# A change to a kernel

A Trainium2 kernel in raw Bass. Each change is traced through the code before it is run; then its result is given, and at the end why.

## The inputs

From the reference program:

~~~python
kernel_name = 'mk_decoder_postln_d2_seqx_r8_79bf08'
~~~

The reference program's inputs, by name, type and shape:

~~~text
x: float32 [16, 128, 256]
ctx_2048: float32 [16, 128, 256]
fside_S2_0: float32 [128]
L0_attn_w_attn: float32 [768, 256]
L0_attn_b_attn: float32 [768]
L0_attn_w_proj: float32 [256, 256]
L0_attn_b_proj: float32 [256]
L0_xattn_ssm_kernel: float32 [16, 256]
L0_xattn_D: float32 [16]
L0_ffn_W_g: float32 [1024, 256]
L0_ffn_W_u: float32 [1024, 256]
L0_ffn_W_d: float32 [256, 1024]
L1_attn_W_in: float32 [256, 1288]
L1_attn_conv_w: float32 [4, 768]
L1_attn_conv_b: float32 [768]
L1_attn_dt_bias: float32 [8]
L1_attn_A_log: float32 [8]
L1_attn_D: float32 [8]
L1_attn_norm_scale: float32 [512]
L1_attn_W_out: float32 [512, 256]
L1_xattn_k: float32 [16, 256]
L1_ffn_w_gate: float32 [1024, 256]
L1_ffn_w_up: float32 [1024, 256]
L1_ffn_w_down: float32 [256, 1024]
~~~

## The kernel

This version passes the check below. Parts that the changes do not touch are left out, as marked.

~~~python
from contextlib import ExitStack
import numpy as np
import concourse.bass as bass
from concourse import mybir
F32 = mybir.dt.float32
BF16 = mybir.dt.bfloat16
ALU = mybir.AluOpType
ACT = mybir.ActivationFunctionType
AX = mybir.AxisListType
P = 128
B, S, D = 16, 128, 256
C = D // P
# ... lines 13 to 16 left out
FF = 1024
FC = FF // P
ROUND = 12582912.0
def upto(eng, sem, value):
    if not (isinstance(value, int) and value <= 0):
        eng.wait_ge(sem, value)
# ... lines 23 to 25 left out
def pipeline(eng, depth, step, n=B):
    first = depth + 1 + (depth + 1) % 2
    for a in range(first):
        step([a - lag if a >= lag else None for lag in range(depth)], a % 2)
    with eng.Fori(0, (n - first) // 2) as i:
        for k in range(2):
            step([2 * i + (first + k - lag) for lag in range(depth)], k)
    for a in range(n, n + depth - 1):
        step([a - lag if a - lag < n else None for lag in range(depth)], a % 2)
def items(eng, item, n=B):
    pipeline(eng, 1, lambda t, k: item(t[0], k), n)
class Chip:
    def __init__(self, nc):
        self.nc = nc
        self.whole = ExitStack()
        self.scope = self.whole
        self.sems = []
    def sb(self, name, shape, dt=F32):
        return self.scope.enter_context(self.nc.sbuf_tensor(name, shape, dt))
    def bank(self, name, dt=F32):
        return self.scope.enter_context(self.nc.psum_tensor(name, [P, 2048 // (4 if dt == F32 else 2)], dt))
    def sem(self, name):
        handle = self.nc.alloc_semaphore(name=name)
        self.sems.append(handle)
        return handle
def tok(b):
    return bass.ts(b, S)
def attention(ch, T, d):
# ... lines 54 to 73 left out
    Y = [ch.sb(f"at_y{k}", [P, D]) for k in range(2)]
    XN = [ch.sb(f"at_xn{k}", [P, D]) for k in range(2)]
    MX = [ch.sb(f"at_mx{k}", [P, H0]) for k in range(2)]
    RC = [ch.sb(f"at_rc{k}", [P, H0]) for k in range(2)]
    ST = [ch.sb(f"at_st{k}", [P, 6]) for k in range(2)]
    MV = [ch.sb(f"at_mv{k}", [P, 2]) for k in range(2)]
    VE = [ch.sb(f"at_ve{k}", [P, 1]) for k in range(2)]
    RS = [ch.sb(f"at_rs{k}", [P, 1]) for k in range(2)]
    bQK, bV, bS0, bS1, bP0, bP1, bCT, bO = [ch.bank(f"at_b{i}") for i in range(8)]
    bS, bPT = [bS0, bS1], [bP0, bP1]
    weights_in, xT_in = ch.sem("at_weights_in"), [ch.sem(f"at_xT_in{k}") for k in range(2)]
    consts = ch.sem("at_consts")
# ... lines 86 to 88 left out
    k_spread, scored, max_made, shifted, exped = (ch.sem(f"at_{n}") for n in ("k_spread", "scored", "max_made", "shifted", "exped"))
    p_turned, p_kept, ctx_made, ctx_kept, ctx_back = (ch.sem(f"at_{n}") for n in ("p_turned", "p_kept", "ctx_made", "ctx_kept", "ctx_back"))
    sum_inv, normed, cn_turned, cn_kept, projected = (ch.sem(f"at_{n}") for n in ("sum_inv", "normed", "cn_turned", "cn_kept", "projected"))
    res_ready, summed, stats1, stats2, eps_added, rstd, ln_done = (ch.sem(f"at_{n}") for n in ("res_ready", "summed", "stats1", "stats2", "eps_added", "rstd", "ln_done"))
    x_turned, x_kept = ch.sem("at_x_turned"), ch.sem("at_x_kept")
    X, XT, ident, identb = T["X"], T["XT"], T["ident"], T["identb"]
    with nc.Block() as block:
        @block.sync
        def _(sp):
            def load(a, k):
                upto(sp, v_made, a - 1)
                sp.dma_start(XTb[k][:, :, :], d["xT"][:, :, tok(a)]).then_inc(xT_in[k], 16)
# ... lines 101 to 255 left out
        def _(dve):
# ... lines 257 to 268 left out
            def step(t, k):
# ... lines 270 to 278 left out
                if e is not None:
                    dve.wait_ge(ctx_back, e + 1)
                    cb = bO[:, :].rearrange("p (h e) -> p h e", h=H0)
# ... lines 282 to 308 left out
            def step(t, k):
                a, b, c, e, f = t
                q = 1 - k
                if e is not None:
                    if isinstance(e, int) and e == 0:
                        pool.wait_ge(weights_in, 48)
                    nc.gpsimd.tensor_tensor(XR[q][:, :], X[:, e, :], bp[:, :], ALU.add).then_inc(res_ready, 1)
                if a is not None:
                    pool.wait_ge(qk_kept, a + 1)
                    upto(pool, scored, 4 * a - 4)
                    for g in range(2):
                        m = nc.gpsimd.tensor_tensor(KBD[k][:, g, :, :], QK[k][:, 2 + g, :].unsqueeze(1).broadcast_to([P, G0, S]),
                                                    hmask[:, :].unsqueeze(2).broadcast_to([P, G0, S]), ALU.mult)
                    m.then_inc(k_spread, 1)
                if e is not None:
                    inv_std(pool, nc, T, MV[q], VE[q], RS[q], T["eps5"], stats2, eps_added, rstd, e)
# ... lines 325 to 331 left out
def inv_std(pool, nc, T, mv, ve, rs, eps, stats, eps_added, rstd, b):
    pool.wait_ge(stats, b + 1)
    nc.gpsimd.tensor_tensor(ve[:, :], mv[:, 1:2], eps[:, :], ALU.add).then_inc(eps_added, 1)
    pool.wait_ge(eps_added, b + 1)
    nc.gpsimd.tensor_tensor(rs[:, :], ve[:, :], T["mhalf"][:, :], ALU.pow).then_inc(rstd, 1)
def norm(dve, nc, y, xn, mv, rs, rstd, ln_done, b):
    dve.wait_ge(rstd, b + 1)
    nc.vector.tensor_scalar(xn, y[:, :], mv[:, 0:1], rs[:, :], ALU.subtract, ALU.mult).then_inc(ln_done, 1)
def mixer(ch, T, d, name, toep, skip):
# ... lines 341 to 344 left out
    bY = [[[ch.bank(f"{name}_y{k}{c}{h}") for h in range(2)] for c in range(C)] for k in range(2)]
    diag_done = ch.sem(f"{name}_diag_done")
    t_here, kv_made, conved, multed, reduced = (ch.sem(f"{name}_{n}") for n in ("t_here", "kv_made", "conved", "multed", "reduced"))
    MIX, CTXT, XT = T["MIX"], T["CTXT"], T["XT"]
# ... lines 349 to 388 left out
                    m = nc.vector.scalar_tensor_tensor(toep[:, h, 0:P], T["ident"][:, :], T["mixD"][:, h:h + 1],
                                                       toep[:, h, 0:P], ALU.mult, ALU.add)
# ... lines 391 to 404 left out
class Chain:
    def __init__(self, eng, sem, n):
        self.eng, self.sem, self.n = eng, sem, n
    def start(self, item):
        self.item, self.j = item, 0
    def __call__(self, instruction, wait=True):
        instruction.then_inc(self.sem, 1)
        self.j += 1
        if wait:
            self.eng.wait_ge(self.sem, self.n * self.item + self.j)
def ffn0(ch, T, d):
    nc = ch.nc
    def two(name, shape, dt=F32):
        return [ch.sb(f"f0_{name}{k}", shape, dt) for k in range(2)]
    XN = two("xn", [P, D])
    XA, Y, Z, Q, QT = two("xa", [P, C, S]), two("y", [P, D]), two("z", [P, D]), two("q", [P, D], BF16), two("qt", [P, C, S], BF16)
    SL, PM, Y2 = two("sl", [P, FF]), two("pm", [P, FF]), two("y2", [P, D])
    PMT = ch.sb("f0_pmt", [P, FC, S])
    ST, MV, VE, RS = two("st", [P, 6]), two("mv", [P, 2]), two("ve", [P, 1]), two("rs", [P, 1])
    ST2, MV2, VE2, RS2 = two("st2", [P, 6]), two("mv2", [P, 2]), two("ve2", [P, 1]), two("rs2", [P, 1])
    ST3, MV3, VE3, RS3 = two("st3", [P, 6]), two("mv3", [P, 2]), two("ve3", [P, 1]), two("rs3", [P, 1])
    SC, INV = two("sc", [P, 1]), two("inv", [P, 1])
    bTX, bG0, bG1, bU0, bU1, bDN, bXT = [ch.bank(f"f0_b{i}") for i in range(7)]
# ... lines 428 to 433 left out
    X, XT, MIX, ident, identb, wgu, wd = (T[n] for n in ("X", "XT", "MIX", "ident", "identb", "wgu0", "wd0"))
    with nc.Block() as block:
# ... lines 436 to 445 left out
        def _(pe):
            def step(t, k):
# ... lines 448 to 467 left out
                if b is not None:
                    pe.wait_ge(s["q_kept"], b + 1)
                    for bank, made, off in ((bG, "g_made", 0), (bU, "u_made", FF)):
                        for n in range(2):
# ... lines 472 to 479 left out
                            m.then_inc(s[made], 1)
                if f is not None:
# ... lines 482 to 485 left out
                    m.then_inc(s["x_turned"], 1)
# ... lines 487 to 496 left out
        def _(act):
            def step(t, q):
                y, a, b, c, e, f = t
                k = 1 - q
                if b is not None:
                    act.wait_ge(s["q_turned"], b + 1)
                    nc.scalar.copy(QT[q][:, :, :], bQT[:, 0:D].rearrange("p (c s) -> p c s", c=C)).then_inc(s["q_kept"], 1)
                if b is not None:
                    for n in range(2):
                        act.wait_ge(s["g_made"], 2 * b + n + 1)
                        nc.scalar.activation(SL[q][:, bass.ts(n, 512)], bG[n][:, :], ACT.Silu,
                                             scale=INV[q][:, :]).then_inc(s["silu_made"], 1)
                if y is not None:
                    upto(act, s["mix_turned"], y - 1)
                    nc.scalar.copy(XA[q][:, :, :], MIX[:, :, tok(y)]).then_inc(s["mix_in"], 1)
                if f is not None:
                    act.wait_ge(s["x_turned"], f + 1)
                    nc.scalar.copy(XT[:, :, tok(f)], bXT[:, 0:D].rearrange("p (c s) -> p c s", c=C)).then_inc(s["x_kept"], 1)
                    nc.scalar.copy(X[:, f, :], XN[k][:, :]).then_inc(s["xn_free"], 1)
                if c is not None:
                    for n in range(2):
                        act.wait_ge(s["p_turned"], 2 * c + n + 1)
                        nc.scalar.copy(PMT[:, 4 * n:4 * n + 4, :], bG[n][:, :].rearrange("p (r s) -> p r s", r=4)).then_inc(s["p_kept"], 1)
            pipeline(act, 6, step)
        @block.vector
        def _(dve):
            dve.sem_inc(s["xn_free"], 2)
            quant = Chain(dve, s["quant"], 5)
            def gate(c, k, n):
                dve.wait_ge(s["silu_made"], 2 * c + n + 1)
                dve.wait_ge(s["u_made"], 2 * c + n + 1)
                nc.vector.scalar_tensor_tensor(PM[k][:, bass.ts(n, 512)], bU[n][:, :], INV[k][:, :], SL[k][:, bass.ts(n, 512)],
                                               ALU.mult, ALU.mult).then_inc(s["p_made"], 1)
            def step(t, k):
# ... lines 531 to 534 left out
                if a is not None:
                    dve.wait_ge(s["mix_turned"], a + 1)
                    nc.vector.tensor_tensor(Y[k][:, :], bTX[:, 0:D], X[:, a, :], ALU.add).then_inc(s["summed"], 1)
                if a is not None:
                    dve.wait_ge(s["summed"], a + 1)
                    nc.vector.bn_stats(ST[k][:, :], Y[k][:, :]).then_inc(s["stats1"], 1)
                    held(dve, s["stats1"], a + 1, T["dve_passed"])
                    nc.vector.bn_aggr(MV[k][:, :], ST[k][:, :]).then_inc(s["stats2"], 1)
                if c is not None:
                    gate(c, k, 1)
                if f is not None:
                    dve.wait_ge(s["xn_free"], f + 1)
                    norm(dve, nc, Y2[k], XN[k][:, :], MV3[k], RS3[k], s["rstd3"], s["normed3"], f)
                if a is not None:
                    norm(dve, nc, Y[k], X[:, a, :], MV[k], RS[k], s["rstd"], s["normed"], a)
                    held(dve, s["normed"], a + 1, T["dve_passed"])
                    nc.vector.bn_stats(ST2[k][:, :], X[:, a, :]).then_inc(s["stats21"], 1)
                    held(dve, s["stats21"], a + 1, T["dve_passed"])
                    nc.vector.bn_aggr(MV2[k][:, :], ST2[k][:, :]).then_inc(s["stats22"], 1)
                if e is not None:
                    dve.wait_ge(s["downed"], e + 1)
                    nc.vector.tensor_tensor(Y2[q][:, :], bDN[:, 0:D], X[:, e, :], ALU.add).then_inc(s["down_free"], 1)
                    dve.wait_ge(s["down_free"], e + 1)
                    nc.vector.bn_stats(ST3[q][:, :], Y2[q][:, :]).then_inc(s["stats31"], 1)
                if a is not None:
                    quant.start(a)
                    dve.wait_ge(s["rstd2"], a + 1)
                    quant(nc.vector.tensor_scalar(Z[k][:, :], X[:, a, :], MV2[k][:, 0:1], RS2[k][:, :], ALU.subtract, ALU.mult), wait=False)
                if e is not None:
                    held(dve, s["stats31"], e + 1, T["dve_passed"])
                    nc.vector.bn_aggr(MV3[q][:, :], ST3[q][:, :]).then_inc(s["stats3"], 1)
                if a is not None:
                    dve.wait_ge(s["quant"], 5 * a + 1)
                    quant(nc.vector.tensor_reduce(INV[k][:, :], Z[k][:, :], op=ALU.max, axis=AX.X, apply_absolute_value=True))
                    quant(nc.vector.tensor_scalar(INV[k][:, :], INV[k][:, :], 1.0 / 127, None, ALU.mult))
                    quant(nc.vector.reciprocal(SC[k][:, :], INV[k][:, :]))
                    quant(nc.vector.tensor_scalar(Z[k][:, :], Z[k][:, :], SC[k][:, :], 127.0, ALU.mult, ALU.min))
                    nc.vector.tensor_scalar(Z[k][:, :], Z[k][:, :], -128.0, ROUND, ALU.max, ALU.add).then_inc(s["shifted"], 1)
                    dve.wait_ge(s["shifted"], a + 1)
                    nc.vector.tensor_scalar(Q[k][:, :], Z[k][:, :], ROUND, None, ALU.subtract).then_inc(s["q_made"], 1)
            pipeline(dve, 5, step)
        @block.gpsimd
        def _(pool):
            def step(t, k):
                a, b, c, e, f = t
                q = 1 - k
                if a is not None:
                    inv_std(pool, nc, T, MV[k], VE[k], RS[k], T["eps5"], s["stats2"], s["eps_added"], s["rstd"], a)
                    inv_std(pool, nc, T, MV2[k], VE2[k], RS2[k], T["eps8"], s["stats22"], s["eps_added2"], s["rstd2"], a)
                if e is not None:
                    inv_std(pool, nc, T, MV3[q], VE3[q], RS3[q], T["eps5"], s["stats3"], s["eps_added3"], s["rstd3"], e)
            pipeline(pool, 5, step)
NH, HP = 8, 64
DI = NH * HP
CC = (DI + 2 * P) // P
def late_tiles(ch, T):
    for n, shape in (("win", [P, C, DI + CC * P]), ("wout", [P, 4, D]), ("ns", [P, 4]), ("cw", [P, CC, 4]), ("cb", [P, CC]), ("dcol", [P, 4]),
                     ("wdt", [P, C, NH]), ("dt_bias", [P, NH]), ("a_log", [P, NH])):
        T[n] = ch.sb(n + "_late", shape)
# ... lines 594 to 869 stand in the diff
            nc.gpsimd.memset(unrnd[:, :], -ROUND)
            nc.gpsimd.memset(allones[:, :], 1.0).then_inc(consts, 1)
# ... lines 872 to 904 stand in the diff
        return [ch.sb(f"f1_{name}{k}", shape, dt) for k in range(2)]
    bo, had = ch.sb("f1_bo", [P, P]), ch.sb("f1_had", [P, 2, 2 * P])
    grp, bias, rnd, unrnd = ch.sb("f1_grp", [P, P]), ch.sb("f1_bias", [P, 1]), ch.sb("f1_rnd", [P, 1]), ch.sb("f1_unrnd", [P, 1])
    XA, CT, E, Y = two("xa", [P, C, S]), two("ct", [P, D]), two("e", [P, D]), two("y", [P, D])
    U1, U2, Z = ch.sb("f1_usum", [P, D]), ch.sb("f1_ures", [P, D]), ch.sb("f1_z", [P, D])
    Q, QT = two("q", [P, D], BF16), two("qt", [P, C, S], BF16)
    H, H2 = two("h", [P, FF]), two("hmix", [P, FF])
    SL = two("silu", [P, FF])
    H1, V, R, W = (ch.sb("f1_" + n, [P, FF], BF16 if n == "w8" else F32) for n in ("hs1", "v", "r", "w8"))
    HT, WT = ch.sb("f1_ht", [P, FC, S]), ch.sb("f1_wt", [P, FC, S], BF16)
    Y2, O = two("ydown", [P, D]), two("o", [P, D])
    ST, MV, VE, RS = two("st", [P, 6]), two("mv", [P, 2]), two("ve", [P, 1]), two("rs", [P, 1])
    ST3, MV3, VE3, RS3 = two("sto", [P, 6]), two("mvo", [P, 2]), two("veo", [P, 1]), two("rso", [P, 1])
    SC, INV, GS, US, HI, SH, FS = (two(n, [P, 1]) for n in ("sc", "inv", "gs", "us", "hi", "sh", "fs"))
    bTX, bG0, bG1, bU0, bU1, bDN = [ch.bank(f"f1_b{i}") for i in range(6)]
    bQT, bWT = ch.bank("f1_bq", BF16), ch.bank("f1_bw", BF16)
    bG, bU = [bG0, bG1], [bU0, bU1]
    names = ("w_in w_ready consts mix_in mix_turned summed stats1 stats2 eps_added rstd normed quant q_made q_turned q_kept g_made u_made silu_made "
             "h_made s1_made s2_made h_turned h_kept v_made v_kept peaks sh_made rounded clipped w_made w_turned w_kept downed down_free "
             "stats31 stats3 eps_added3 rstd3 o_made skip_in skip_added").split()
    s = {n: ch.sem("f1_" + n) for n in names}
    ctx_in, out_done = ([ch.sem(f"f1_{n}{k}") for k in range(2)] for n in ("ctx_in", "out_done"))
    X, MIX, ident, identb, wgu, wd, ws = (T[n] for n in ("X", "MIX", "ident", "identb", "wgu1", "wd1", "wscale"))
    def halves(t, w, i):
        return t[:, :].rearrange("p (g t r) -> p g t r", t=2, r=w * P)[:, :, i, :]
    with nc.Block() as block:
        @block.sync
        def _(sp):
            for dst, src in ((grp[:, :], d["groups"]), (bias[:, :], d["skip_bias"]), (had[:, :, :], d["had"])):
                sp.dma_start(dst, src).then_inc(s["w_in"], 16)
            def step(t, k):
                a, h, q = t[0], t[7], 1 - k
                if a is not None:
                    upto(sp, s["summed"], a - 1)
                    sp.dma_start(CT[k][:, :], d["ctx"][a]).then_inc(ctx_in[k], 16)
                if h is not None:
                    sp.wait_ge(s["o_made"], h + 1)
                    sp.dma_start(out[h], O[q][:, :]).then_inc(out_done[q], 16)
            pipeline(sp, 8, step)
            for k in range(2):
                sp.wait_ge(out_done[k], 16 * B // 2)
        @block.tensor
        def _(pe):
            pe.wait_ge(s["w_ready"], 1)
            pe.wait_ge(s["w_in"], 48)
            def products(bank, made, off, b, q, n):
# ... lines 951 to 953 left out
                m.then_inc(s[made], 1)
# ... lines 955 to 1147 left out
            def step(t, q):
                y, a, b, c, e, f, g, h = t
                k = 1 - q
                if h is not None:
                    inv_std(pool, nc, T, MV3[k], VE3[k], RS3[k], T["eps5"], s["stats3"], s["eps_added3"], s["rstd3"], h)
                if a is not None:
                    inv_std(pool, nc, T, MV[k], VE[k], RS[k], T["eps5"], s["stats2"], s["eps_added"], s["rstd"], a)
                if c is not None:
                    upto(pool, s["s2_made"], c)
                    pool.wait_ge(s["h_made"], 2 * c + 2)
                    butterfly(4, H[k], H1, "s1_made")
                if y is not None:
                    upto(pool, s["mix_turned"], y - 1)
                    held(pool, ctx_in[q], 8 * y - 8 * q + 16, T["pool_passed"])
                    nc.gpsimd.tensor_tensor(E[q][:, :], X[:, y, :], CT[q][:, :], ALU.mult).then_inc(s["skip_in"], 1)
                if c is not None:
                    pool.wait_ge(s["s1_made"], c + 1)
                    butterfly(2, H1, H2[k], "s2_made")
            pipeline(pool, 8, step)
def program(nc, d, out):
    ch = Chip(nc)
    with ch.whole:
        T = {n: ch.sb(n, s, t) for n, s, t in (
            ("X", [P, B, D], F32), ("XT", [P, C, NT], F32), ("CTXT", [P, C, NT], F32), ("MIX", [P, C, NT], F32),
            ("ident", [P, P], F32), ("identb", [P, P], BF16), ("eps5", [P, 1], F32), ("eps8", [P, 1], F32),
            ("mhalf", [P, 1], F32), ("mixD", [P, HM], F32), ("toep", [P, HM, 2 * P], F32),
            ("wgu0", [P, C, 2 * FF], BF16), ("wd0", [P, FC, D], F32), ("wgu1", [P, C, 2 * FF], BF16), ("wd1", [P, FC, D], BF16),
            ("wscale", [P, 3], F32), ("DT", [P, B, 8], F32), ("CUM", [P, S], F32), ("tri", [P, P], F32),
            )}
        T["cum_rows"] = nc.dram_tensor("cum_rows", (P, S), F32, kind="Internal").ap()
# ... lines 1178 to 1263 left out
~~~

## The check

Each version is built for the chip and then run in the instruction-level simulator with its race detector on. The run must end, and the outputs must be finite and agree with the reference within bounds. A version can fail by a data race, a semaphore race, a deadlock, NaN or inf, wrong values, a read of memory that it has not written, or a refusal by the build. The simulator fills memory that was never written with NaN and refuses most reads of bytes that still belong to an earlier tile.

## Change 1, to the kernel above

~~~diff
--- before.py
+++ after.py
@@ -594,276 +594,324 @@
 def staging_tiles(ch, T):
     for n, r, w in (("wg1", C, FF), ("wu1", C, FF), ("wd1_raw", FC, D)):
         T[n] = ch.sb(n + "_staged", [P, r, w])
+GB = 4
+GS_ = GB * S
+NG = B // GB
+UNITS = [("x", r) for r in range(CC)] + [("z", r) for r in range(4)]
+NU = len(UNITS)
 def state_space(ch, T, d):
     nc = ch.nc
     def two(name, shape, dt=F32):
         return [ch.sb(f"ss_{name}{k}", shape, dt) for k in range(2)]
     ones = ch.sb("ss_ones", [P, 1])
-    spare = T["wd0"][:, :, :].rearrange("p (n k) w -> p n (k w)", n=4)
+    spare = T["wd0"][:, :, :].rearrange("p (n k) w -> p n k w", n=4).rearrange("p n k w -> p n (k w)")
     XDT = [spare[:, k] for k in range(2)]
     XDS = [spare[:, 2 + k].rearrange("p (r s) -> p r s", s=S) for k in range(2)]
     spare = T["MIX"][:, :, :].rearrange("p c (k h s) -> p (c k) h s", k=2, h=NH)
     ROW, LA = [spare[:, k] for k in range(2)], [spare[:, 2 + k] for k in range(2)]
-    RAW, CV, XC = two("raw", [P, CC, S]), two("cv", [P, CC, S]), two("xc", [P, CC, S])
-    SZ, XS = two("sz", [P, 4, S]), two("xs", [P, DI])
-    TAP0 = two("tapn", [P, CC, S])
+    XC, SZ = two("xc", [P, CC, GS_]), two("sz", [P, 4, GS_])
+    XS = two("xs", [P, DI])
     Y1, Y2, SQ, CBM = ch.sb("ss_ysum", [P, 4, S]), two("y2", [P, 4, S]), two("sq", [P, 4, S]), two("cbm", [P, S])
     VY, RY = two("vy", [P, 1]), two("ry", [P, 1])
-    Y, XN, ST, MV, VE, RS = two("y", [P, D]), two("xn", [P, D]), two("st", [P, 6]), two("mv", [P, 2]), two("ve", [P, 1]), two("rs", [P, 1])
-    bZ, bX0, bX1, bXT, bCB, bY, bT, bO = [ch.bank(f"ss_b{i}") for i in range(8)]
-    names = ("ones_set xbc_made raw_kept tap3_made tap0_made tap taps_made xc_made xs_turned xs_kept cb_made cbm_made args_made exped m_made "
-             "z_made sz_made y_made y1_made y2_made sq_made ss_made vy_made ry_made out_made out_free stats1 stats2 "
-             "eps_added rstd normed x_turned x_kept xn_free").split()
+    Y, ST, MV, VE, RS = two("y", [P, D]), two("st", [P, 6]), two("mv", [P, 2]), two("ve", [P, 1]), two("rs", [P, 1])
+    bX0, bX1, bX2, bXT, bCB, bY, bT, bO = [ch.bank(f"ss_b{i}") for i in range(8)]
+    bX = [bX0, bX1, bX2]
+    names = ("ones_set unit_made tap3_made tap tapped xc_made xs_turned xs_kept xds_made xdt_made cb_made cbm_made args_made exped m_made "
+             "sz_made y_made y1_made y2_made sq_made ss_made vy_made ry_made out_made out_free stats1 stats2 "
+             "eps_added rstd normed x_turned x_kept").split()
     s = {n: ch.sem("ss_" + n) for n in names}
     row_in = [ch.sem(f"ss_row_in{k}") for k in range(2)]
     X, XT, DT, CUM, ident, tri, win, wout, cw, cb, dcol = (T[n] for n in ("X", "XT", "DT", "CUM", "ident", "tri", "win", "wout", "cw", "cb", "dcol"))
     ea = ch.sb("dt_ea", [P, NH])
-    du, de, dt_, dr, dz, dz2, dp, dm, da = (ch.sb(f"dt_{n}", [P, B, NH]) for n in "u e t r z z2 p m a".split())
+    temps = XC[1][:, 3:6, :].rearrange("p r (n b h) -> p (r n) b h", n=4, b=B)
+    du, de, dt_, dr, dz, dz2, dp, dm, da = (temps[:, n] for n in range(9))
     cumt = ch.sb("dt_cumt", [P, S])
-    dtT = T["wd0"][0:NH, :, :].rearrange("p r w -> p (r w)")
     allones, rnd, unrnd = ch.sb("dt_ones", [P, P]), ch.sb("dt_rnd", [P, 1]), ch.sb("dt_unrnd", [P, 1])
     part, inv = ch.sb("dt_part", [P, 3]), ch.sb("dt_inv", [P, 3])
-    dt_made, dt_kept, dt_turned, dt_exped, math, pre, cum_made, cum_kept, cum_out = (
-        ch.sem(f"dt_{n}") for n in "made kept turned exped math pre cum_made cum_kept cum_out".split())
+    dt_made, dt_exped, math, pre, cum_made, cum_kept, cum_out = (
+        ch.sem(f"dt_{n}") for n in "made exped math pre cum_made cum_kept cum_out".split())
     consts, part_made, totalled, scales, rounded, clipped, wout_made = (
         ch.sem(f"tern_{n}") for n in "consts part_made totalled scales rounded clipped wout_made".split())
     ws = T["wscale"]
     staged = [T[n][:, :, :].rearrange("p r w -> p (r w)") for n in ("wg1", "wu1", "wd1_raw")]
-    bD = [bZ, bXT, bY, bO]
+    def slot_units(i):
+        g, t = i // GB + 1, i % GB
+        if g >= NG or i < 0:
+            return []
+        a, e = ((0, 3), (3, 6), (6, 8), (8, 10))[t]
+        return [NU * g + n for n in range(a, e)]
+    def freed(eng, n):
+        if n >= 0:
+            g, (kind, r) = n // NU, UNITS[n % NU]
+            if kind == "x":
+                eng.wait_ge(s["tapped"], CC * g + r + 1)
+            else:
+                eng.wait_ge(s["sz_made"], 4 * g + r + 1)
+    def steps(step):
+        for i in range(B + 3):
+            step(i, *(i - lag if 0 <= i - lag < B else None for lag in range(4)))
     with nc.Block() as block:
         @block.sync
         def _(sp):
             sp.wait_ge(cum_kept, 1)
             sp.dma_start(T["cum_rows"], cumt[:, :]).then_inc(cum_out, 16)
             sp.wait_ge(cum_out, 16)
-            def load(a, k):
+            for a in range(B):
                 upto(sp, s["args_made"], a - 1)
-                sp.dma_start(ROW[k][:, :, :].rearrange("p h s -> p (h s)"),
-                             T["cum_rows"].rearrange("(b h) s -> b (h s)", b=B)[bass.ds(a, 1), :].broadcast_to([P, NH * S])).then_inc(row_in[k], 16)
-            items(sp, load)
+                sp.dma_start(ROW[a % 2][:, :, :].rearrange("p h s -> p (h s)"),
+                             T["cum_rows"].rearrange("(b h) s -> b (h s)", b=B)[bass.ds(a, 1), :].broadcast_to([P, NH * S])).then_inc(row_in[a % 2], 16)
         @block.tensor
         def _(pe):
-            for n in range(4):
+            for b in range(B):
                 for c in range(C):
-                    mm = nc.tensor.matmul(bD[n][0:NH, :], T["wdt"][:, c, :], XT[:, c, bass.ts(n, 512)], start=(c == 0), stop=(c == C - 1))
-                mm.then_inc(dt_made, 1)
-                if n == 2:
-                    pe.wait_ge(consts, 1)
-                    pe.wait_ge(part_made, 1)
-                    nc.tensor.matmul(bCB[:, 2 * S:2 * S + 3], allones[:, :], part[:, :], start=True, stop=True).then_inc(totalled, 1)
-            for b in range(B):
-                pe.wait_ge(dt_kept, b // 4 + 1)
-                mm = nc.tensor.transpose(bT[:, bass.ts(b, NH)], dtT[:, tok(b)], T["ident"][0:NH, 0:NH])
-            mm.then_inc(dt_turned, 1)
+                    mm = nc.tensor.matmul(bT[:, bass.ts(b, NH)], XT[:, c, tok(b)], T["wdt"][:, c, :], start=(c == 0), stop=(c == C - 1))
+            mm.then_inc(dt_made, 1)
+            pe.wait_ge(consts, 1)
+            pe.wait_ge(part_made, 1)
+            nc.tensor.matmul(bCB[:, 2 * S:2 * S + 3], allones[:, :], part[:, :], start=True, stop=True).then_inc(totalled, 1)
             pe.wait_ge(s["ones_set"], 1)
-            def step(t, k):
-                a, b, c, e, f, g = t
-                q = 1 - k
-                if isinstance(a, int) and a == 1:
-                    pe.wait_ge(math, 15)
-                    av = da[:, :, :].rearrange("p b h -> p (b h)")
-                    nc.tensor.matmul(bCB[:, S:2 * S], av, tri[:, :], start=True, stop=True)
-                    nc.tensor.matmul(bCB[:, 0:S], tri[:, :], av, start=True, stop=True).then_inc(cum_made, 1)
-                if a is not None:
-                    upto(pe, s["raw_kept"], a)
-                    for r in range(CC):
-                        bank = bX0 if r < 4 else bX1
-                        for h in range(C):
-                            m = nc.tensor.matmul(bank[:, bass.ts(r % 4, S)], win[:, h, DI + P * r:DI + P * r + P], XT[:, h, tok(a)],
-                                                 start=(h == 0), stop=(h == C - 1))
-                    m.then_inc(s["xbc_made"], 1)
-                if c is not None:
-                    pe.wait_ge(s["xc_made"], c + 1)
+            def unit(n):
+                freed(pe, n - len(bX))
+                g, (kind, r) = n // NU, UNITS[n % NU]
+                off = DI + P * r if kind == "x" else P * r
+                for h in range(C):
+                    m = nc.tensor.matmul(bX[n % 3][:, :], win[:, h, off:off + P], XT[:, h, bass.ts(g, GS_)], start=(h == 0), stop=(h == C - 1))
+                m.then_inc(s["unit_made"], 1)
+            for n in range(5):
+                unit(n)
+            pe.wait_ge(math, 15)
+            av = da[:, :, :].rearrange("p b h -> p (b h)")
+            nc.tensor.matmul(bCB[:, S:2 * S], av, tri[:, :], start=True, stop=True)
+            nc.tensor.matmul(bCB[:, 0:S], tri[:, :], av, start=True, stop=True).then_inc(cum_made, 1)
+            for n in range(5, NU):
+                unit(n)
+            def step(i, c, e, f, g):
+                more = slot_units(i)
+                if c is not None:
+                    k, t = c % 2, tok(c % GB)
+                    xc = XC[(c // GB) % 2]
+                    pe.wait_ge(s["xc_made"], c // GB + 1)
                     upto(pe, s["xs_kept"], c)
                     for r in range(4):
-                        m = nc.tensor.transpose(bXT[:, bass.ts(r, P)], XC[k][:, r, :], ident[:, :])
+                        m = nc.tensor.transpose(bXT[:, bass.ts(r, P)], xc[:, r, t], ident[:, :])
                     m.then_inc(s["xs_turned"], 1)
                     if f is not None:
                         upto(pe, s["vy_made"], f)
+                    if c == 0:
+                        pe.wait_ge(cum_kept, 2)
                     upto(pe, s["cbm_made"], c)
-                    nc.tensor.matmul(bCB[:, 0:S], XC[k][:, 4, :], XC[k][:, 5, :], start=True, stop=True).then_inc(s["cb_made"], 1)
-                if e is not None:
+                    nc.tensor.matmul(bCB[:, 0:S], xc[:, 4, t], xc[:, 5, t], start=True, stop=True).then_inc(s["cb_made"], 1)
+                if e is not None:
+                    q = e % 2
                     upto(pe, s["y1_made"], e)
                     pe.wait_ge(s["m_made"], e + 1)
+                    pe.wait_ge(s["xdt_made"], e + 1)
                     for h in range(NH):
                         o = HP * (h % 2)
                         m = nc.tensor.matmul(bY[o:o + HP, bass.ts(h // 2, S)], XDT[q][:, bass.ts(h, HP)], LA[q][:, h, :], start=True, stop=True)
                     m.then_inc(s["y_made"], 1)
-                if c is not None:
-                    upto(pe, s["sz_made"], c)
-                    for r in range(4):
-                        for h in range(C):
-                            m = nc.tensor.matmul(bZ[:, bass.ts(r, S)], win[:, h, bass.ts(r, P)], XT[:, h, tok(c)], start=(h == 0), stop=(h == C - 1))
-                    m.then_inc(s["z_made"], 1)
+                for n in more[:2]:
+                    unit(n)
                 if g is not None:
                     pe.wait_ge(s["normed"], g + 1)
                     upto(pe, s["x_kept"], g)
+                    if g == 0:
+                        pe.wait_ge(pre, 1)
                     for h in range(C):
-                        m = nc.tensor.transpose(bT[:, bass.ts(h, S)], XN[q][:, bass.ts(h, P)], ident[:, :])
+                        m = nc.tensor.transpose(bT[:, bass.ts(h, S)], X[:, g, bass.ts(h, P)], ident[:, :])
                     m.then_inc(s["x_turned"], 1)
                 if f is not None:
+                    q = f % 2
                     pe.wait_ge(s["sq_made"], f + 1)
                     if c is not None:
                         pe.wait_ge(s["cbm_made"], c + 1)
                     else:
                         pe.wait_ge(s["vy_made"], f)
                     for r in range(4):
-                        m = nc.tensor.matmul(bCB[:, S:S + 1], SQ[k][:, r, :], ones[:, :], start=(r == 0), stop=(r == 3))
+                        m = nc.tensor.matmul(bCB[:, S:S + 1], SQ[q][:, r, :], ones[:, :], start=(r == 0), stop=(r == 3))
                     m.then_inc(s["ss_made"], 1)
                     upto(pe, s["out_free"], f)
-                    if isinstance(f, int) and f == 0:
+                    if f == 0:
                         pe.wait_ge(wout_made, 4)
                     for r in range(4):
-                        m = nc.tensor.matmul(bO[:, 0:D], Y2[k][:, r, :], wout[:, r, :], start=(r == 0), stop=(r == 3))
+                        m = nc.tensor.matmul(bO[:, 0:D], Y2[q][:, r, :], wout[:, r, :], start=(r == 0), stop=(r == 3))
                     m.then_inc(s["out_made"], 1)
-            pipeline(pe, 6, step)
+                for n in more[2:]:
+                    unit(n)
+            steps(step)
         @block.scalar
         def _(act):
             nc.scalar.activation(ea[:, :], T["a_log"][:, :], ACT.Exp)
-            def keep(n):
-                act.wait_ge(dt_made, n + 1)
-                nc.scalar.copy(dtT[:, bass.ts(n, 512)], bD[n][0:NH, :]).then_inc(dt_kept, 1)
             def whole(i):
                 nc.scalar.activation(staged[i], staged[i], ACT.Identity, scale=inv[:, i:i + 1], bias=rnd[:, :]).then_inc(rounded, 1)
-            for n in range(4):
-                keep(n)
-            act.wait_ge(scales, 3)
-            act.wait_ge(consts, 1)
-            whole(0)
-            act.wait_ge(pre, 1)
-            nc.scalar.activation(de[:, :, :], de[:, :, :], ACT.Exp).then_inc(dt_exped, 1)
             def subtract(i):
                 act.wait_ge(clipped, i + 1)
                 nc.scalar.activation(T["wgu1"][:, :, bass.ts(i, FF)], T[("wg1", "wu1")[i]][:, :, :], ACT.Identity, bias=unrnd[:, :])
-            def step(t, k):
-                a, b, c, e, f, g = t
-                q = 1 - k
-                if c is not None:
-                    upto(act, s["m_made"], c - 1)
-                    act.wait_ge(s["taps_made"], c + 1)
-                    for r in range(CC):
-                        m = nc.scalar.activation(XC[k][:, r, :], CV[k][:, r, :], ACT.Silu, bias=cb[:, r:r + 1])
-                    m.then_inc(s["xc_made"], 1)
-                if a is not None:
-                    act.wait_ge(s["xbc_made"], a + 1)
-                    nc.scalar.copy(RAW[k][:, 0:4, :], bX0[:, :].rearrange("p (r s) -> p r s", r=4))
-                    nc.scalar.copy(RAW[k][:, 4:6, :], bX1[:, 0:2 * S].rearrange("p (r s) -> p r s", r=2)).then_inc(s["raw_kept"], 1)
-                if c is not None:
+            def unit(n):
+                g, (kind, r) = n // NU, UNITS[n % NU]
+                act.wait_ge(s["unit_made"], n + 1)
+                if kind == "x":
+                    if r == 0 and g >= 2:
+                        act.wait_ge(s["cb_made"], GB * (g - 1))
+                        act.wait_ge(s["xds_made"], GB * (g - 1))
+                    nc.scalar.activation(XC[g % 2][:, r, :], bX[n % 3][:, :], ACT.Identity, scale=cw[:, r, 3:4], bias=cb[:, r:r + 1]).then_inc(s["tap3_made"], 1)
+                else:
+                    if r == 0 and g >= 2:
+                        act.wait_ge(s["y2_made"], GB * (g - 1))
+                    nc.scalar.activation(SZ[g % 2][:, r, :], bX[n % 3][:, :], ACT.Silu).then_inc(s["sz_made"], 1)
+            def silu(g):
+                act.wait_ge(s["tapped"], CC * g + CC)
+                nc.scalar.activation(XC[g % 2][:, :, :], XC[g % 2][:, :, :], ACT.Silu).then_inc(s["xc_made"], 1)
+            act.wait_ge(pre, 1)
+            nc.scalar.activation(de[:, :, :], de[:, :, :], ACT.Exp).then_inc(dt_exped, 1)
+            for n in range(CC):
+                unit(n)
+            act.wait_ge(scales, 3)
+            act.wait_ge(consts, 1)
+            for n in range(CC, NU):
+                unit(n)
+            silu(0)
+            whole(0)
+            def step(i, c, e, f, g):
+                more = slot_units(i)
+                if c is not None:
+                    k = c % 2
                     act.wait_ge(s["xs_turned"], c + 1)
+                    upto(act, s["xdt_made"], c - 1)
                     nc.scalar.copy(XS[k][:, :], bXT[:, :]).then_inc(s["xs_kept"], 1)
                     act.wait_ge(s["args_made"], c + 1)
                     nc.scalar.activation(LA[k][:, :, :], LA[k][:, :, :], ACT.Exp).then_inc(s["exped"], 1)
+                for n in more[:2]:
+                    unit(n)
                 if g is not None:
                     act.wait_ge(s["x_turned"], g + 1)
                     nc.scalar.copy(XT[:, :, tok(g)], bT[:, 0:D].rearrange("p (c s) -> p c s", c=C)).then_inc(s["x_kept"], 1)
-                    nc.scalar.copy(X[:, g, :], XN[q][:, :]).then_inc(s["xn_free"], 1)
-                if c is not None:
-                    act.wait_ge(s["z_made"], c + 1)
-                    nc.scalar.activation(SZ[k][:, :, :], bZ[:, :].rearrange("p (r s) -> p r s", r=4), ACT.Silu).then_inc(s["sz_made"], 1)
-                if e is not None:
+                if e is not None:
+                    q = e % 2
                     upto(act, s["ss_made"], e - 1)
                     act.wait_ge(s["y2_made"], e + 1)
                     nc.scalar.activation(SQ[q][:, :, :], Y2[q][:, :, :], ACT.Square).then_inc(s["sq_made"], 1)
-                if isinstance(a, int) and a == 0:
-                    whole(1)
-                    whole(2)
-                    subtract(0)
-                    subtract(1)
-            pipeline(act, 6, step)
+                for n in more[2:]:
+                    unit(n)
+                if more and i % GB == GB - 1:
+                    silu(i // GB + 1)
+                if i in (1, 2):
+                    whole(i)
+                if i in (4, 5):
+                    subtract(i - 4)
+            steps(step)
         @block.vector
         def _(dve):
             for i in range(3):
                 mm = nc.vector.tensor_reduce(part[:, i:i + 1], staged[i], op=ALU.add, axis=AX.X, apply_absolute_value=True)
             mm.then_inc(part_made, 1)
+            dve.wait_ge(dt_made, 1)
+            chain = Chain(dve, math, 0)
+            chain.start(0)
+            bc = T["dt_bias"][:, :].unsqueeze(1).broadcast_to([P, B, NH])
+            chain(nc.vector.tensor_tensor(du[:, :, :], bT[:, 0:S].rearrange("p (b h) -> p b h", b=B), bc, ALU.add))
+            nc.vector.tensor_scalar(dm[:, :, :], du[:, :, :], 0.0, None, ALU.max)
+            nc.vector.scalar_tensor_tensor(de[:, :, :], du[:, :, :], -1.0, du[:, :, :], ALU.mult, ALU.min).then_inc(pre, 1)
             dve.wait_ge(totalled, 1)
             nc.vector.tensor_scalar(ws[:, :], bCB[:, 2 * S:2 * S + 3], 1.0 / (FF * D), 1e-5, ALU.mult, ALU.max).then_inc(scales, 1)
             dve.wait_ge(scales, 1)
             nc.vector.reciprocal(inv[:, :], ws[:, :]).then_inc(scales, 2)
+            dve.wait_ge(dt_exped, 1)
+            chain(nc.vector.tensor_scalar(dt_[:, :, :], de[:, :, :], 2.0, None, ALU.add))
+            chain(nc.vector.reciprocal(dr[:, :, :], dt_[:, :, :]))
+            chain(nc.vector.tensor_tensor(dz[:, :, :], de[:, :, :], dr[:, :, :], ALU.mult))
+            chain(nc.vector.tensor_tensor(dz2[:, :, :], dz[:, :, :], dz[:, :, :], ALU.mult))
+            chain(nc.vector.tensor_scalar(dp[:, :, :], dz2[:, :, :], 1.0 / 15, None, ALU.mult))
+            for n in (13, 11, 9, 7, 5, 3):
+                chain(nc.vector.scalar_tensor_tensor(dp[:, :, :], dp[:, :, :], 1.0 / n, dz2[:, :, :], ALU.add, ALU.mult))
+            chain(nc.vector.scalar_tensor_tensor(dt_[:, :, :], dp[:, :, :], 1.0, dz[:, :, :], ALU.add, ALU.mult))
+            chain(nc.vector.scalar_tensor_tensor(DT[:, :, :], dt_[:, :, :], 2.0, dm[:, :, :], ALU.mult, ALU.add))
+            ec = ea[:, :].unsqueeze(1).broadcast_to([P, B, NH])
+            chain(nc.vector.scalar_tensor_tensor(da[:, :, :], DT[:, :, :], -1.0, ec, ALU.mult, ALU.mult))
+            def tap(u, j):
+                g, r = u // CC, u % CC
+                n, sh = 2 - j, j + 1
+                bank = bX[(NU * g + r) % 3][:, :].rearrange("p (b s) -> p b s", b=GB)
+                acc = XC[g % 2][:, r, :].rearrange("p (b s) -> p b s", b=GB)
+                if j == 0:
+                    dve.wait_ge(s["tap3_made"], u + 1)
+                else:
+                    dve.wait_ge(s["tap"], 2 * u + j)
+                m = nc.vector.scalar_tensor_tensor(acc[:, :, sh:S], bank[:, :, 0:S - sh], cw[:, r, n:n + 1], acc[:, :, sh:S], ALU.mult, ALU.add)
+                m.then_inc(s["tapped" if j == 2 else "tap"], 1)
+            for u in range(3):
+                for j in range(3):
+                    tap(u, j)
+            dve.wait_ge(cum_made, 1)
+            nc.vector.tensor_copy(cumt[:, :], bCB[:, S:2 * S]).then_inc(cum_kept, 1)
+            nc.vector.tensor_copy(CUM[:, :], bCB[:, 0:S]).then_inc(cum_kept, 1)
+            for u in range(3, CC):
+                for j in range(3):
+                    tap(u, j)
             def clip(i):
                 dve.wait_ge(rounded, i + 1)
                 nc.vector.tensor_scalar(staged[i], staged[i], ROUND + 1.0, ROUND - 1.0, ALU.min, ALU.max).then_inc(clipped, 1)
-            dve.wait_ge(dt_turned, 1)
-            step = Chain(dve, math, 0)
-            step.start(0)
-            bc = T["dt_bias"][:, :].unsqueeze(1).broadcast_to([P, B, NH])
-            step(nc.vector.tensor_tensor(du[:, :, :], bT[:, 0:S].rearrange("p (b h) -> p b h", b=B), bc, ALU.add))
-            nc.vector.tensor_scalar(dm[:, :, :], du[:, :, :], 0.0, None, ALU.max)
-            nc.vector.scalar_tensor_tensor(de[:, :, :], du[:, :, :], -1.0, du[:, :, :], ALU.mult, ALU.min).then_inc(pre, 1)
-            clip(0)
-            dve.wait_ge(dt_exped, 1)
-            step(nc.vector.tensor_scalar(dt_[:, :, :], de[:, :, :], 2.0, None, ALU.add))
-            step(nc.vector.reciprocal(dr[:, :, :], dt_[:, :, :]))
-            step(nc.vector.tensor_tensor(dz[:, :, :], de[:, :, :], dr[:, :, :], ALU.mult))
-            step(nc.vector.tensor_tensor(dz2[:, :, :], dz[:, :, :], dz[:, :, :], ALU.mult))
-            step(nc.vector.tensor_scalar(dp[:, :, :], dz2[:, :, :], 1.0 / 15, None, ALU.mult))
-            for n in (13, 11, 9, 7, 5, 3):
-                step(nc.vector.scalar_tensor_tensor(dp[:, :, :], dp[:, :, :], 1.0 / n, dz2[:, :, :], ALU.add, ALU.mult))
-            step(nc.vector.scalar_tensor_tensor(dt_[:, :, :], dp[:, :, :], 1.0, dz[:, :, :], ALU.add, ALU.mult))
-            step(nc.vector.scalar_tensor_tensor(DT[:, :, :], dt_[:, :, :], 2.0, dm[:, :, :], ALU.mult, ALU.add))
-            ec = ea[:, :].unsqueeze(1).broadcast_to([P, B, NH])
-            step(nc.vector.scalar_tensor_tensor(da[:, :, :], DT[:, :, :], -1.0, ec, ALU.mult, ALU.mult))
-            dve.sem_inc(s["xn_free"], 2)
-            def tap(b, q, n):
-                sh = 3 - n
-                for r in range(CC):
-                    m = nc.vector.scalar_tensor_tensor(CV[q][:, r, sh:S], RAW[q][:, r, 0:S - sh], cw[:, r, n:n + 1],
-                                                       CV[q][:, r, sh:S], ALU.mult, ALU.add)
-                m.then_inc(s["tap"], 1)
-            def step(t, k):
-                a, b, c, e, f, g = t
-                q = 1 - k
-                if isinstance(a, int) and a == 1:
-                    clip(1)
-                    dve.wait_ge(cum_made, 1)
-                    nc.vector.tensor_copy(cumt[:, :], bCB[:, S:2 * S]).then_inc(cum_kept, 1)
-                    nc.vector.tensor_copy(CUM[:, :], bCB[:, 0:S]).then_inc(cum_kept, 1)
-                if isinstance(c, int) and c == 0:
-                    dve.wait_ge(cum_kept, 2)
-                if c is not None:
-                    dve.wait_ge(row_in[k], 8 * c - 8 * k + 16)
-                    for h in range(NH):
-                        m = nc.vector.tensor_scalar(LA[k][:, h, :], ROW[k][:, h, :], CUM[:, bass.ds(8 * c + h, 1)], 0.0, ALU.subtract, ALU.min)
-                    m.then_inc(s["args_made"], 1)
+            def step(i, c, e, f, g):
+                xs = [CC * (n // NU) + n % NU for n in slot_units(i) if n % NU < CC]
+                taps = [(u, j) for u in xs for j in range(3)]
                 if g is not None:
+                    q = g % 2
                     dve.wait_ge(s["out_made"], g + 1)
                     dve.wait_ge(s["ry_made"], g + 1)
                     nc.vector.scalar_tensor_tensor(Y[q][:, :], bO[:, 0:D], RY[q][:, :], X[:, g, :], ALU.mult, ALU.add).then_inc(s["out_free"], 1)
                     dve.wait_ge(s["out_free"], g + 1)
                     nc.vector.bn_stats(ST[q][:, :], Y[q][:, :]).then_inc(s["stats1"], 1)
+                if c is not None:
+                    k = c % 2
+                    dve.wait_ge(s["cb_made"], c + 1)
+                    nc.vector.tensor_tensor(CBM[k][:, :], bCB[:, 0:S], tri[:, :], ALU.mult).then_inc(s["cbm_made"], 1)
+                if g is not None:
+                    q = g % 2
                     held(dve, s["stats1"], g + 1, T["dve_passed"])
                     nc.vector.bn_aggr(MV[q][:, :], ST[q][:, :]).then_inc(s["stats2"], 1)
-                if b is not None:
-                    dve.wait_ge(s["tap3_made"], b + 1)
-                    tap(b, q, 2)
+                if taps:
+                    tap(*taps[0])
+                if e is not None:
+                    q = e % 2
+                    dve.wait_ge(s["y_made"], e + 1)
+                    dve.wait_ge(s["xds_made"], e + 1)
+                    nc.vector.tensor_tensor(Y1[:, :, :], bY[:, :].rearrange("p (r s) -> p r s", r=4), XDS[q][:, :, :], ALU.add).then_inc(s["y1_made"], 1)
+                if taps:
+                    tap(*taps[1])
+                if e is not None:
+                    q = e % 2
+                    dve.wait_ge(s["y1_made"], e + 1)
+                    dve.wait_ge(s["sz_made"], 4 * (e // GB) + 4)
+                    nc.vector.tensor_tensor(Y2[q][:, :, :], Y1[:, :, :], SZ[(e // GB) % 2][:, :, tok(e % GB)], ALU.mult).then_inc(s["y2_made"], 1)
+                if taps:
+                    tap(*taps[2])
+                    tap(*taps[3])
                 if g is not None:
-                    dve.wait_ge(s["xn_free"], g + 1)
-                    norm(dve, nc, Y[q], XN[q][:, :], MV[q], RS[q], s["rstd"], s["normed"], g)
-                if c is not None:
-                    dve.wait_ge(s["cb_made"], c + 1)
-                    nc.vector.tensor_tensor(CBM[k][:, :], bCB[:, 0:S], tri[:, :], ALU.mult).then_inc(s["cbm_made"], 1)
-                if b is not None:
-                    dve.wait_ge(s["tap"], 2 * b + 1)
-                    tap(b, q, 1)
-                if e is not None:
-                    dve.wait_ge(s["y_made"], e + 1)
-                    nc.vector.tensor_tensor(Y1[:, :, :], bY[:, :].rearrange("p (r s) -> p r s", r=4), XDS[q][:, :, :], ALU.add).then_inc(s["y1_made"], 1)
-                if b is not None:
-                    dve.wait_ge(s["tap"], 2 * b + 2)
-                    dve.wait_ge(s["tap0_made"], b + 1)
-                    nc.vector.tensor_tensor(CV[q][:, :, 3:S], CV[q][:, :, 3:S], TAP0[q][:, :, 0:S - 3], ALU.add).then_inc(s["taps_made"], 1)
-                if e is not None:
-                    dve.wait_ge(s["y1_made"], e + 1)
-                    dve.wait_ge(s["sz_made"], e + 1)
-                    nc.vector.tensor_tensor(Y2[q][:, :, :], Y1[:, :, :], SZ[q][:, :, :], ALU.mult).then_inc(s["y2_made"], 1)
+                    norm(dve, nc, Y[g % 2], X[:, g, :], MV[g % 2], RS[g % 2], s["rstd"], s["normed"], g)
+                if taps:
+                    tap(*taps[4])
+                if c is not None:
+                    k = c % 2
+                    dve.wait_ge(s["exped"], c + 1)
+                    dve.wait_ge(s["cbm_made"], c + 1)
+                    nc.vector.scalar_tensor_tensor(LA[k][:, :, :], LA[k][:, :, :], 1.0, CBM[k][:, :].unsqueeze(1).broadcast_to([P, NH, S]),
+                                                   ALU.min, ALU.mult).then_inc(s["m_made"], 1)
+                if taps:
+                    tap(*taps[5])
+                    tap(*taps[6])
                 if f is not None:
+                    q = f % 2
                     dve.wait_ge(s["ss_made"], f + 1)
-                    nc.vector.tensor_scalar(VY[k][:, :], bCB[:, S:S + 1], 1.0 / DI, 1e-5, ALU.mult, ALU.add).then_inc(s["vy_made"], 1)
-                if isinstance(a, int) and a == 2:
-                    clip(2)
-                if isinstance(a, int) and a == 3:
+                    nc.vector.tensor_scalar(VY[q][:, :], bCB[:, S:S + 1], 1.0 / DI, 1e-5, ALU.mult, ALU.add).then_inc(s["vy_made"], 1)
+                if taps:
+                    tap(*taps[7])
+                    tap(*taps[8])
+                if i in (2, 3, 4):
+                    clip(i - 2)
+                if i == 5:
                     dve.wait_ge(clipped, 3)
                     nc.vector.tensor_scalar(T["wd1"][:, :, :], T["wd1_raw"][:, :, :], ROUND, None, ALU.subtract)
-            pipeline(dve, 6, step)
+            steps(step)
         @block.gpsimd
         def _(pool):
             nc.gpsimd.memset(rnd[:, :], ROUND)
@@ -872,33 +920,32 @@
             for r_ in range(4):
                 nc.gpsimd.tensor_scalar(T["wout"][:, r_, :], T["wout"][:, r_, :], T["ns"][:, r_:r_ + 1], None, ALU.mult).then_inc(wout_made, 1)
             nc.gpsimd.memset(ones[:, :], 1.0).then_inc(s["ones_set"], 1)
-            def product_with_tap(n, dst, made, q):
-                nc.gpsimd.tensor_tensor(dst[q][:, :, :], RAW[q][:, :, :], cw[:, :, n].unsqueeze(2).broadcast_to([P, CC, S]), ALU.mult).then_inc(s[made], 1)
-            def step(t, k):
-                a, b, c, e, f, g = t
-                q = 1 - k
+            def args(c):
+                k = c % 2
+                pool.wait_ge(row_in[k], 16 * (c // 2 + 1))
+                if c == 0:
+                    pool.wait_ge(cum_kept, 2)
+                upto(pool, s["y_made"], c - 1)
+                nc.gpsimd.tensor_tensor(LA[k][:, :, :], ROW[k][:, :, :], CUM[:, bass.ts(c, NH)].unsqueeze(2).broadcast_to([P, NH, S]),
+                                        ALU.subtract).then_inc(s["args_made"], 1)
+            args(0)
+            def step(i, c, e, f, g):
                 if g is not None:
                     pool.wait_ge(s["vy_made"], g + 1)
-                    nc.gpsimd.tensor_tensor(RY[q][:, :], VY[q][:, :], T["mhalf"][:, :], ALU.pow).then_inc(s["ry_made"], 1)
-                if b is not None:
-                    upto(pool, s["xc_made"], b - 1)
-                    pool.wait_ge(s["raw_kept"], b + 1)
-                    product_with_tap(3, CV, "tap3_made", q)
-                if g is not None:
-                    inv_std(pool, nc, T, MV[q], VE[q], RS[q], T["eps5"], s["stats2"], s["eps_added"], s["rstd"], g)
-                if b is not None:
-                    product_with_tap(0, TAP0, "tap0_made", q)
-                if c is not None:
+                    nc.gpsimd.tensor_tensor(RY[g % 2][:, :], VY[g % 2][:, :], T["mhalf"][:, :], ALU.pow).then_inc(s["ry_made"], 1)
+                if c is not None:
+                    k = c % 2
                     upto(pool, s["y1_made"], c - 1)
-                    pool.wait_ge(s["xc_made"], c + 1)
-                    nc.gpsimd.tensor_tensor(XDS[k][:, :, :], XC[k][:, 0:4, :], dcol[:, :].unsqueeze(2).broadcast_to([P, 4, S]), ALU.mult)
+                    pool.wait_ge(s["xc_made"], c // GB + 1)
+                    nc.gpsimd.tensor_tensor(XDS[k][:, :, :], XC[(c // GB) % 2][:, 0:4, tok(c % GB)], dcol[:, :].unsqueeze(2).broadcast_to([P, 4, S]), ALU.mult).then_inc(s["xds_made"], 1)
                     held(pool, s["xs_kept"], c + 1, T["pool_passed"])
                     nc.gpsimd.tensor_tensor(XDT[k][:, :].rearrange("p (h e) -> p h e", h=NH), XS[k][:, :].rearrange("p (h e) -> p h e", h=NH),
-                                            DT[:, c, :].unsqueeze(2).broadcast_to([P, NH, HP]), ALU.mult)
-                    pool.wait_ge(s["exped"], c + 1)
-                    pool.wait_ge(s["cbm_made"], c + 1)
-                    nc.gpsimd.tensor_tensor(LA[k][:, :, :], LA[k][:, :, :], CBM[k][:, :].unsqueeze(1).broadcast_to([P, NH, S]), ALU.mult).then_inc(s["m_made"], 1)
-            pipeline(pool, 6, step)
+                                            DT[:, c, :].unsqueeze(2).broadcast_to([P, NH, HP]), ALU.mult).then_inc(s["xdt_made"], 1)
+                if g is not None:
+                    inv_std(pool, nc, T, MV[g % 2], VE[g % 2], RS[g % 2], T["eps5"], s["stats2"], s["eps_added"], s["rstd"], g)
+                if c is not None and c + 1 < B:
+                    args(c + 1)
+            steps(step)
 def ffn1(ch, T, d, out):
     nc = ch.nc
     def two(name, shape, dt=F32):
~~~

### Trace

1. The diff, in order:
   - Constants GB=4, GS_=512, NG=4, NU=10 and `UNITS`.
   - Tiles: XC becomes 2×[P,6,512] and SZ becomes 2×[P,4,512]; RAW, CV, TAP0, XN and dtT go. The dt temporaries become views of `XC[1][:, 3:6, :]`.
   - PSUM: bZ, bX0, bX1 become bX0..bX2.
   - Semaphores: unit_made, tapped, xds_made, xdt_made are new.
   - Helpers `slot_units`, `freed`, `steps`; the loops are unrolled.
   - PE: dt products go straight to bT; projections become 512-wide units.
   - ACT: tap 3 plus bias from PSUM, whole-group Silu, no X copy.
   - DVE: taps from PSUM, norm into X, the LA mask product.
   - Pool: `args` and the reordered XDS/XDT work.

2. Shapes. `temps` splits 512 into n=4, b=16, h=8 and gives 12 entries, of which 9 are used. `du` is row 3 cols 0:128 and `da` is row 5 cols 0:128. wd0 [P,8,256] gives four 512-wide slices. A unit output is 512 fp32, one 2 KiB bank. Banks: three bX plus bXT, bCB, bY, bT, bO, eight in all.

3. Space. Removed: RAW, CV, TAP0, old XC at 6144 bytes each, SZ 4096, XN 2048, temporaries 4608, or 35328. Added: 24576+16384=40960. Net growth is 5632 bytes. The printed persistent, late and staged tiles come to about 132 KiB without toep, and this scope adds about 58 KiB. HM is left out, so no exact total forms; at 16 heads toep adds 16 KiB, which still leaves a little room below about 208 KiB.

4. The dt product: `XT[:, c, tok(b)]` is stationary (K=128, M=128) and wdt gives 8 columns, so bT holds token on the partition and (b h) on columns, as `du` reads it. Each b closes its two-matmul group before the next `start`, so cleared bits cost nothing; the Trainium skill's page on PSUM says only bits are cleared, not data. `pre` then guards the g==0 transpose into bT.

5. Do temporaries get overwritten early? ACT first writes XC[1] row 3 at unit 13. PE issues it after `pe.wait_ge(math, 15)`, and the chain counts 1+5+6+3=15. Row 5 comes at unit 15, after the cum matmuls that read `da`; TensorE completes matmuls in order, and ACT waits `unit_made`. Closed.

6. Startup deadlock? PE units 3 and 4 wait tapped 1 and 2. DVE taps u=0..2 after the chain, needing only tap3_made 1..3 from ACT, which needs `pre` and the exp. PE then passes math 15 and cum; DVE copies cum and taps 3..5. Unit 8 waits tapped 6, unit 9 waits sz_made 1. ACT reaches silu(0) at tapped 6. The ACT wait `scales, 3` was met before the DVE chain went on. It flows.

7. Bank reuse. `freed(pe, n - 3)` waits for tapped on x units and sz_made on z units. A tap waits tap3_made u+1, so ACT has finished its read of the bank before DVE begins. Unit 13 waits tapped 7 (unit 10), unit 16 waits tapped 10 (unit 13), unit 20 waits sz_made 8 (unit 17). No two engines share a bank at once.

8. Tap order: u=6 waits tap 13, then 14, with two tap increments per u, so u=0..5 leave 12. Shifts j=0,1,2 use taps 2,1,0 with sh 1,2,3 inside each batch of 128; nothing crosses a batch. Tap 3 and the bias come from ACT's scale and bias. Silu waits tapped 6g+6. The result equals the old convolution.

9. Trip i=0: units 10,11 then 12. DVE does CBM after cb_made 1, then taps 6/j0, which need ACT unit 10; ACT waits args_made 1 first, and pool's `args(0)` needs only row_in and cum_kept 2. taps[6] needs unit 12 at PE's step end, and nothing there waits on later DVE work.

10. Trip i=5 (c=5, e=4, f=3, g=2; units 23,24,25). taps[0] needs unit 23, issued after y; y needs m_made 5 from the last trip. DVE norm comes after taps[3], which needs unit 24, and PE issues unit 24 before waiting `normed`. taps[6] needs unit 25, behind PE's f section, which waits sq_made 4, cbm_made 6 and out_free 3, all available before taps[6]. VY follows later, and PE does not wait for it in this trip. ACT's Square waits y2_made 5, ahead of taps[2]. No cycle. Units 24 and 25 need tapped 14 and 15 from trip 4.

11. Reuse of XC[0] at g=2: unit 20 waits cb_made 4 and xds_made 4; the transposes precede cb on PE. SZ[0] at unit 26 (i=6) waits y2_made 4, reached at i=4. Group 3 waits 8, likewise met in time.

12. Does ACT overwrite XT before a unit reads it? At i=8..11 ACT writes tokens 5..8 while group 3 (tokens 12..15) is read. Token 4g' is written at i=4g'+3, after its units ended at 4g'-1, through x_turned. X[:, g] is now written by norm after DVE's own read, with rstd waited in between; PE waits normed.

13. LA, XDT, XS. `args(c)` waits y_made c-1, so batch c-2's matmul is finished. ACT's XS copy waits xdt_made c-1. Pool's XDT and XDS wait y1_made c-1. PE now waits both m_made and xdt_made, and DVE waits xds_made. row_in[k] wants 16·(c//2+1), and the sender waits args_made a-1, so one load per semaphore is in flight.

14. The clamp `min 0` before Exp is gone. Masked entries may be positive and Exp may grow, even overflow. `min 1.0` then multiplies by CBM: inf becomes 1, and 1·0=0 in the masked half. Unmasked arguments are at most about 0, so the value is unchanged. NaN would need inf−inf, which does not arise. An inf could exist in LA between the steps, if the left-out a_log and dt_bias are large; outputs stay finite.

15. bCB: cb at c waits vy_made f and cbm_made c; the ss product waits cbm_made c+1. At the tail i=16, f=14 waits vy_made 14, set at i=15. c==0 waits cum_kept 2.

16. Staged weights: whole(0) before the steps, whole(1) and whole(2) at i=1,2; clips at i=2,3,4 wait rounded 1,2,3; subtract at i=4,5 waits clipped 1,2; wd1 at i=5 waits clipped 3. All met.

17. Weighing: no unordered pair, cycle or value change was found. The riskiest new access is the reuse of XC[1] over the dt temporaries, closed by math 15 followed by unit_made. The residual risk is an intermediate inf in LA, which `ALU.min` with 1.0 absorbs. The forecast is a pass.

Verdict before the run: it passes the check (chance of passing: 80 in 100).

### Result

The version produced NaN or inf.

~~~text
NonfiniteError: dt.float32@MIX_set+2048:[[4096, 128], [1, 1024]]_acted has 2488 nonfinite elements, 1.898193359375%
~~~

## Trying a fix

Step 14 foresaw inf in LA and wrongly held it harmless. `MIX_set+2048` with 1024 elements is `LA[0]`; `_acted` most likely marks ACT's Exp, and 2488 of its 128×1024 results are nonfinite. The check rejects that write, before `min 1.0` can absorb it. Pool must clamp the arguments first.

~~~diff
--- before.py
+++ after.py
@@ -927,6 +927,7 @@
                     pool.wait_ge(cum_kept, 2)
                 upto(pool, s["y_made"], c - 1)
-                nc.gpsimd.tensor_tensor(LA[k][:, :, :], ROW[k][:, :, :], CUM[:, bass.ts(c, NH)].unsqueeze(2).broadcast_to([P, NH, S]),
-                                        ALU.subtract).then_inc(s["args_made"], 1)
+                for h in range(NH):
+                    m = nc.gpsimd.tensor_scalar(LA[k][:, h, :], ROW[k][:, h, :], CUM[:, bass.ds(NH * c + h, 1)], 0.0, ALU.subtract, ALU.min)
+                m.then_inc(s["args_made"], 1)
             args(0)
             def step(i, c, e, f, g):
~~~

Each head is subtracted and clamped to at most zero in one Pool instruction, so Exp stays within 0 and 1. Column `NH * c + h` is the one that the former slice gave head h, so unmasked values stay as they were. No tile or semaphore is added; `args_made` still rises once per batch, on the last of eight instructions. The risks are a build refusal of the two-operation form on Pool, or a hidden fault elsewhere. Chance of passing: 82 in 100.

The patched version passed the check.

The run confirms that clamping before Exp clears the nonfinite values; the patched version was not run on a chip. The patch cures the fault and keeps the subtraction on Pool, giving up its single instruction for eight. "Pool must clamp the arguments first" is too strict: a clamp on another engine, ordered before Exp, would also serve. The later `ALU.min` with 1.0 is now redundant, and could go.

## Why change 1 failed

The check names NaN or inf as a failure, and the message applies it to an intermediate. `da` carries the factor -1.0, so `ROW - CUM` is positive in the half that `tri` later zeroes, and fp32 exp overflows above about 88.7. Before the change, `0.0, ALU.subtract, ALU.min` bounded the argument.

On a chip, if `min` makes 1 of inf, the masked zero would leave the outputs finite. This is not run.

The trace in hindsight. Step 14 assumed that only outputs count when it wrote "outputs stay finite". The stated check lists "NaN or inf" as a failure of its own, beside the demand that the outputs be finite. Step 17 repeated the dismissal.

The size could be estimated from the printed code. `DT` is a softplus, about 0.69 at zero, and `tri` sums 128 tokens. With `ea` near 1 the masked difference already reaches about 88, and a larger `ea` passes the limit early. The patched version bounds that difference whatever the weights are.

Step 7 has a wrong count. Unit 20 waits `freed(pe, 17)`; 17 % 10 = 7 is z with r = 1, so the value is `4 * 1 + 1 + 1` = 6, not 8. The bank is still freed correctly, so nothing follows from it.

To carry over. When a clamp moves from before an Exp to after it, bound the Exp argument over the masked elements too, and ask whether the check inspects intermediate writes; a later `min` and mask may keep the outputs finite, but they come too late for a check that inspects the write that made the inf.
